# Fetching expert numbers in groups of four for the expert-weight loads on the SP queue

A Trainium2 kernel in raw Bass, reviewed for correctness before it was run.

## The reference

~~~python
import numpy as np
import jax
import jax.numpy as jnp
def _softmax(x, axis=-1):
    return jax.nn.softmax(x, axis=axis)
def _gelu(x):
    return jax.nn.gelu(x, approximate=True)
def _silu(x):
    return jax.nn.silu(x)
def _sigmoid(x):
    return jax.nn.sigmoid(x)
def _layernorm(x, axis=-1, eps=1e-05):
    m = jnp.mean(x, axis=axis, keepdims=True)
    v = jnp.var(x, axis=axis, keepdims=True)
    return (x - m) / jnp.sqrt(v + eps)
def _scatter_add(tgt, idx, src, axis=0):
    return tgt.at[idx].add(src)
def _segment_sum(src, seg, n):
    return jax.ops.segment_sum(src, seg, n)
kernel_name = 'mk_vit_tower_cls_d1_tok_img512_r4_df463e'
def setup_inputs(seed: int=0):
    np.random.seed(seed)
    _w = jnp.asarray
    def _rec_inputs():
        import jax
        import jax.numpy as jnp
        _rk = jax.random.key(seed)
        x = -0.000392918 + 0.999932 * jax.random.normal(jax.random.fold_in(_rk, 1), (16, 1, 128, 128), jnp.float32)
        cls_tok = 0.02 * jax.random.normal(jax.random.fold_in(_rk, 5), (1, 1, 128), jnp.float32)
        return (x, cls_tok)
    x, cls_tok = _rec_inputs()
    def _L0_tok_setup():
        import math
        import jax, jax.numpy as jnp
        import numpy as np
        PW = PH = 16
        EMB = 128
        HID = 128
        B, H, W = (64, 128, 128)
        L = H // PW * (W // PH)
        SIGMA_ZERO = 0.1
        def _f_noise(x):
            return jnp.sign(x) * jnp.sqrt(jnp.abs(x))
        def _noisy_linear(x, w, b, sw, sb, eps_in, eps_out):
            ei = _f_noise(eps_in)
            eo = _f_noise(eps_out)
            w_n = w + sw * (eo[:, None] * ei[None, :])
            b_n = b + sb * eo
            return x @ w_n.T + b_n
        def _unfold_patches(x):
            b = x.shape[0]
            p = x.reshape(b, H // PW, PW, W // PH, PH)
            p = p.transpose(0, 1, 3, 2, 4)
            return p.reshape(b, L, PW * PH)
        def _pos_encoding(x):
            pos = jnp.arange(L, dtype=jnp.float32)[:, None]
            div = jnp.exp(jnp.arange(0, EMB, 2, dtype=jnp.float32) * (-math.log(10000.0) / EMB))
            ang = pos * div
            pe = jnp.stack([jnp.sin(ang), jnp.cos(ang)], axis=-1).reshape(L, EMB)
            return x + pe[None, :, :]
        key = jax.random.key(seed)
        ks = jax.random.split(key, 12)
        in_f = PW * PH
        sig = SIGMA_ZERO / math.sqrt(in_f)
        bnd1 = 1.0 / math.sqrt(in_f)
        bnd3 = 1.0 / math.sqrt(HID)
        u = lambda k, shape, bnd: jax.random.uniform(k, shape, jnp.float32, -bnd, bnd)
        return {'inputs': jax.random.normal(ks[0], (B, 1, H, W), jnp.float32), 'W1_w': u(ks[1], (HID, in_f), bnd1), 'W1_b': u(ks[2], (HID,), bnd1), 'W1_sw': jnp.full((HID, in_f), sig, jnp.float32), 'W1_sb': jnp.full((HID,), sig, jnp.float32), 'W2_w': u(ks[3], (HID, in_f), bnd1), 'W2_b': u(ks[4], (HID,), bnd1), 'W2_sw': jnp.full((HID, in_f), sig, jnp.float32), 'W2_sb': jnp.full((HID,), sig, jnp.float32), 'W3_w': u(ks[5], (EMB, HID), bnd3), 'W3_b': u(ks[6], (EMB,), bnd3), 'eps_in1': jax.random.normal(ks[7], (in_f,), jnp.float32), 'eps_out1': jax.random.normal(ks[8], (HID,), jnp.float32), 'eps_in2': jax.random.normal(ks[9], (in_f,), jnp.float32), 'eps_out2': jax.random.normal(ks[10], (HID,), jnp.float32)}
    _L0_tok_all = _L0_tok_setup()
    _L0_tok_in = {k: v for k, v in _L0_tok_all.items() if k in ('W1_w', 'W1_b', 'W1_sw', 'W1_sb', 'W2_w', 'W2_b', 'W2_sw', 'W2_sb', 'W3_w', 'W3_b', 'eps_in1', 'eps_out1', 'eps_in2', 'eps_out2')}
    del _L0_tok_all
    def _L0_attn_setup():
        import jax, jax.numpy as jnp
        import numpy as np
        EPS = 1e-08
        def _cum_mean(t):
            n = t.shape[-1]
            denom = jnp.arange(1, n + 1, dtype=t.dtype)
            return jnp.cumsum(t, axis=-1) / denom
        key = jax.random.key(seed)
        ks = jax.random.split(key, 4)
        b, n, dim, h = (2, 512, 128, 8)
        x = jax.random.normal(ks[0], (b, n, dim), dtype=jnp.float32)
        w_qkv = jax.random.normal(ks[1], (dim, 3 * dim), dtype=jnp.float32) * dim ** (-0.5)
        w_out = jax.random.normal(ks[2], (dim, dim), dtype=jnp.float32) * dim ** (-0.5)
        b_out = jnp.zeros((dim,), dtype=jnp.float32)
        norm_g = jnp.ones((1, h, 1, 1), dtype=jnp.float32)
        norm_b = jnp.zeros((1, h, 1, 1), dtype=jnp.float32)
        return {'x': x, 'w_qkv': w_qkv, 'w_out': w_out, 'b_out': b_out, 'norm_g': norm_g, 'norm_b': norm_b}
    _L0_attn_all = _L0_attn_setup()
    _L0_attn_in = {k: v for k, v in _L0_attn_all.items() if k in ('w_qkv', 'w_out', 'b_out', 'norm_g', 'norm_b')}
    del _L0_attn_all
    def _L0_ffn_setup():
        import jax, jax.numpy as jnp
        import numpy as np
        K = 2
        EPS = 1e-06
        def _layernorm(x, gamma, beta):
            mu = jnp.mean(x, axis=-1, keepdims=True)
            var = jnp.mean(jnp.square(x - mu), axis=-1, keepdims=True)
            return (x - mu) * jax.lax.rsqrt(var + EPS) * gamma + beta
        key = jax.random.key(seed)
        ks = jax.random.split(key, 5)
        B, S, D, F, E = (8, 512, 128, 512, 8)
        x = jax.random.normal(ks[0], (B, S, D), dtype=jnp.float32)
        router_w = jax.random.normal(ks[1], (D, E), dtype=jnp.float32) * 0.02
        w1 = jax.random.normal(ks[2], (E, D, F), dtype=jnp.float32) * 0.02
        b1 = jnp.zeros((E, F), dtype=jnp.float32)
        w2 = jax.random.normal(ks[3], (E, F, D), dtype=jnp.float32) * 0.02
        b2 = jnp.zeros((E, D), dtype=jnp.float32)
        gamma = jnp.ones((E, D), dtype=jnp.float32)
        beta = jnp.zeros((E, D), dtype=jnp.float32)
        return {'x': x, 'router_w': router_w, 'w1': w1, 'b1': b1, 'w2': w2, 'b2': b2, 'gamma': gamma, 'beta': beta}
    _L0_ffn_all = _L0_ffn_setup()
    _L0_ffn_in = {k: v for k, v in _L0_ffn_all.items() if k in ('router_w', 'w1', 'b1', 'w2', 'b2', 'gamma', 'beta')}
    del _L0_ffn_all
    return {'x': x, 'cls_tok': cls_tok, 'L0_tok_W1_w': _L0_tok_in['W1_w'], 'L0_tok_W1_b': _L0_tok_in['W1_b'], 'L0_tok_W1_sw': _L0_tok_in['W1_sw'], 'L0_tok_W1_sb': _L0_tok_in['W1_sb'], 'L0_tok_W2_w': _L0_tok_in['W2_w'], 'L0_tok_W2_b': _L0_tok_in['W2_b'], 'L0_tok_W2_sw': _L0_tok_in['W2_sw'], 'L0_tok_W2_sb': _L0_tok_in['W2_sb'], 'L0_tok_W3_w': _L0_tok_in['W3_w'], 'L0_tok_W3_b': _L0_tok_in['W3_b'], 'L0_tok_eps_in1': _L0_tok_in['eps_in1'], 'L0_tok_eps_out1': _L0_tok_in['eps_out1'], 'L0_tok_eps_in2': _L0_tok_in['eps_in2'], 'L0_tok_eps_out2': _L0_tok_in['eps_out2'], 'L0_attn_w_qkv': _L0_attn_in['w_qkv'], 'L0_attn_w_out': _L0_attn_in['w_out'], 'L0_attn_b_out': _L0_attn_in['b_out'], 'L0_attn_norm_g': _L0_attn_in['norm_g'], 'L0_attn_norm_b': _L0_attn_in['norm_b'], 'L0_ffn_router_w': _L0_ffn_in['router_w'], 'L0_ffn_w1': _L0_ffn_in['w1'], 'L0_ffn_b1': _L0_ffn_in['b1'], 'L0_ffn_w2': _L0_ffn_in['w2'], 'L0_ffn_b2': _L0_ffn_in['b2'], 'L0_ffn_gamma': _L0_ffn_in['gamma'], 'L0_ffn_beta': _L0_ffn_in['beta']}
def reference(x, cls_tok, L0_tok_W1_w, L0_tok_W1_b, L0_tok_W1_sw, L0_tok_W1_sb, L0_tok_W2_w, L0_tok_W2_b, L0_tok_W2_sw, L0_tok_W2_sb, L0_tok_W3_w, L0_tok_W3_b, L0_tok_eps_in1, L0_tok_eps_out1, L0_tok_eps_in2, L0_tok_eps_out2, L0_attn_w_qkv, L0_attn_w_out, L0_attn_b_out, L0_attn_norm_g, L0_attn_norm_b, L0_ffn_router_w, L0_ffn_w1, L0_ffn_b1, L0_ffn_w2, L0_ffn_b2, L0_ffn_gamma, L0_ffn_beta):
    import jax
    import jax.numpy as jnp
    def _L0_tok_ref(inputs, W1_w, W1_b, W1_sw, W1_sb, W2_w, W2_b, W2_sw, W2_sb, W3_w, W3_b, eps_in1, eps_out1, eps_in2, eps_out2):
        import math
        import jax, jax.numpy as jnp
        import numpy as np
        PW = PH = 16
        EMB = 128
        HID = 128
        B, H, W = (64, 128, 128)
        L = H // PW * (W // PH)
        SIGMA_ZERO = 0.1
        def _f_noise(x):
            return jnp.sign(x) * jnp.sqrt(jnp.abs(x))
        def _noisy_linear(x, w, b, sw, sb, eps_in, eps_out):
            ei = _f_noise(eps_in)
            eo = _f_noise(eps_out)
            w_n = w + sw * (eo[:, None] * ei[None, :])
            b_n = b + sb * eo
            return x @ w_n.T + b_n
        def _unfold_patches(x):
            b = x.shape[0]
            p = x.reshape(b, H // PW, PW, W // PH, PH)
            p = p.transpose(0, 1, 3, 2, 4)
            return p.reshape(b, L, PW * PH)
        def _pos_encoding(x):
            pos = jnp.arange(L, dtype=jnp.float32)[:, None]
            div = jnp.exp(jnp.arange(0, EMB, 2, dtype=jnp.float32) * (-math.log(10000.0) / EMB))
            ang = pos * div
            pe = jnp.stack([jnp.sin(ang), jnp.cos(ang)], axis=-1).reshape(L, EMB)
            return x + pe[None, :, :]
        x = _unfold_patches(inputs)
        g = _noisy_linear(x, W1_w, W1_b, W1_sw, W1_sb, eps_in1, eps_out1)
        x_gate = g * jnp.tanh(jax.nn.softplus(g))
        x_inner = _noisy_linear(x, W2_w, W2_b, W2_sw, W2_sb, eps_in2, eps_out2)
        x = x_gate * x_inner
        x = x @ W3_w.T + W3_b
        return _pos_encoding(x)
    def _L0_attn_ref(x, w_qkv, w_out, b_out, norm_g, norm_b):
        import jax, jax.numpy as jnp
        import numpy as np
        EPS = 1e-08
        def _cum_mean(t):
            n = t.shape[-1]
            denom = jnp.arange(1, n + 1, dtype=t.dtype)
            return jnp.cumsum(t, axis=-1) / denom
        b, n, dim = x.shape
        h = norm_g.shape[1]
        d = dim // h
        scale = dim ** (-0.5)
        qkv = (x @ w_qkv).reshape(b, n, 3, h, d).transpose(2, 0, 3, 1, 4)
        q, k, v = (qkv[0], qkv[1], qkv[2])
        dots = jnp.einsum('bhid,bhjd->bhij', q, k) * scale
        causal_mask = jnp.triu(jnp.ones((n, n), dtype=bool), k=1)
        dots = jnp.where(causal_mask, 0.0, dots)
        mu = jnp.diagonal(_cum_mean(dots), axis1=-2, axis2=-1)[..., None]
        t = dots - mu
        s = jnp.diagonal(_cum_mean(t * t), axis1=-2, axis2=-1)[..., None]
        normed = t * jax.lax.rsqrt(s + EPS)
        attn = normed * norm_g + norm_b
        attn = jnp.where(causal_mask, 0.0, attn)
        out = jnp.einsum('bhij,bhjd->bhid', attn, v)
        out = out.transpose(0, 2, 1, 3).reshape(b, n, dim)
        return out @ w_out + b_out
    def _L0_ffn_ref(x, router_w, w1, b1, w2, b2, gamma, beta):
        import jax, jax.numpy as jnp
        import numpy as np
        K = 2
        EPS = 1e-06
        def _layernorm(x, gamma, beta):
            mu = jnp.mean(x, axis=-1, keepdims=True)
            var = jnp.mean(jnp.square(x - mu), axis=-1, keepdims=True)
            return (x - mu) * jax.lax.rsqrt(var + EPS) * gamma + beta
        B, S, D = x.shape
        E = w1.shape[0]
        xf = x.reshape(-1, D)
        logits = xf @ router_w
        gate_vals, idx = jax.lax.top_k(logits, K)
        gates = jax.nn.softmax(gate_vals, axis=-1)
        out = jnp.zeros_like(xf)
        for e in range(E):
            h = jax.nn.relu(xf @ w1[e] + b1[e]) @ w2[e] + b2[e]
            y = _layernorm(xf + h, gamma[e], beta[e])
            w = jnp.sum(jnp.where(idx == e, gates, 0.0), axis=-1)
            out = out + w[:, None] * y
        return out.reshape(B, S, D)
    h = _L0_tok_ref(x, L0_tok_W1_w, L0_tok_W1_b, L0_tok_W1_sw, L0_tok_W1_sb, L0_tok_W2_w, L0_tok_W2_b, L0_tok_W2_sw, L0_tok_W2_sb, L0_tok_W3_w, L0_tok_W3_b, L0_tok_eps_in1, L0_tok_eps_out1, L0_tok_eps_in2, L0_tok_eps_out2)
    h = jnp.concatenate([jnp.broadcast_to(cls_tok, (h.shape[0], 1, h.shape[2])), h], axis=1)
    h = h + _L0_attn_ref(_layernorm(h, axis=-1), L0_attn_w_qkv, L0_attn_w_out, L0_attn_b_out, L0_attn_norm_g, L0_attn_norm_b)
    h = h + _L0_ffn_ref(_layernorm(h, axis=-1), L0_ffn_router_w, L0_ffn_w1, L0_ffn_b1, L0_ffn_w2, L0_ffn_b2, L0_ffn_gamma, L0_ffn_beta)
    return h
_drawn_inputs = setup_inputs
def setup_inputs(seed=0):
    import zlib
    import numpy as np
    out = dict(_drawn_inputs(seed))
    spreads = {'L0_tok_W1_sw': (0.0062500000931322575, 0.6),
     'L0_tok_W1_sb': (0.0062500000931322575, 0.6),
     'L0_tok_W2_sw': (0.0062500000931322575, 0.6),
     'L0_tok_W2_sb': (0.0062500000931322575, 0.6),
     'L0_attn_b_out': (0.0, 0.471),
     'L0_attn_norm_g': (1.0, 0.2),
     'L0_attn_norm_b': (0.0, 0.1),
     'L0_ffn_b1': (0.0, 0.8),
     'L0_ffn_b2': (0.0, 2.0),
     'L0_ffn_gamma': (1.0, 0.6),
     'L0_ffn_beta': (0.0, 0.8)}
    factors = {'L0_tok_W1_b': 2.892,
     'L0_tok_W2_b': 2.876,
     'L0_ffn_router_w': 3.45,
     'L0_ffn_w1': 8.0,
     'L0_ffn_w2': 8.0}
    for name, (base, spread) in spreads.items():
        noise = np.random.default_rng([zlib.crc32(name.encode()), seed]).standard_normal(out[name].shape)
        drawn = base * np.exp(spread * noise) if base else spread * noise
        out[name] = jnp.asarray(drawn.astype(out[name].dtype))
    for name, factor in factors.items():
        out[name] = (out[name] * factor).astype(out[name].dtype)
    return out
~~~

## The kernel before

This version passed the check below.

Parts that the change does not touch are left out, as marked.

~~~python
import math
from contextlib import ExitStack
import numpy as np
import concourse.bass as bass
from concourse import mybir
F32 = mybir.dt.float32
I32 = mybir.dt.int32
U32 = mybir.dt.uint32
ALU = mybir.AluOpType
ACT = mybir.ActivationFunctionType
AX = mybir.AxisListType
P = 128
IMAGES, SIDE, PATCH = 16, 128, 16
GRID = SIDE // PATCH
PATCHES = GRID * GRID
TOKENS = IMAGES * PATCHES
FEATURES = PATCH * PATCH
HALVES = FEATURES // P
TILES = TOKENS // P
CLS = TILES // 2
NT = TILES + 1
BANK = 512
CHUNKS = TOKENS // BANK
CT = TILES // CHUNKS
HEADS, HD = 8, 16
HP = HEADS // 2
KEYS = PATCHES + 1
GROUPS = 4
VW = 2 * HD + 2
GT = TILES // GROUPS
GI = IMAGES // GROUPS
EXPERTS, HIDDEN = 8, 512
FT = HIDDEN // P
CHUNK_AT = [0, CLS + 1]
ROUTED = [(0, CLS + 1), (CLS + 1, CLS + 1 + CT // 2), (CLS + 1 + CT // 2, NT)]
PARTS = len(ROUTED)
PART_AT, PART_T = [0, CLS + 1, CLS + 1 + CT // 2], [CT, CT // 2, CT // 2]
PATCH_TILE = [0, CT, CT + CT // 2]
PIECES = [(0, 2), (2, CLS + 1), (CLS + 1, CLS + 3), (CLS + 3, NT)]
PIECE_AT = [0, 2, CLS + 1, CLS + 3]
K = 2
SEG = NT
ROW = P + 3
SLOTS = (K * (TOKENS + 1) + EXPERTS * (P - 1)) // P
LOCAL = 3
SENT = SLOTS - LOCAL
NOWHERE = 16384
SKIP = 1 << 20
PACK = HIDDEN + FT + 2 * P
NW, AHEAD, FIRST_ROWS, ROW_SEMS = 10, 5, 8, 13
LN1_EPS, LN2_EPS, ATT_EPS, MOE_EPS = 1e-5, 1e-5, 1e-8, 1e-6
EXP_CAP = 16384.0
NOISE_COLS = [("w", 4 * P), ("sw", 4 * P), ("ei", 4), ("eo_row", 2 * P), ("eo_col", 2), ("b", 2), ("sb", 2)]
BODY_COLS = [("w3T", P), ("b3", P), ("pos", P), ("ident", P), ("cls", P), ("wq", P), ("wk", P), ("wv", P),
# ... lines 55 to 62 left out
NOISE_AT, NOISE_W = columns(NOISE_COLS)
BODY_AT, BODY_W = columns(BODY_COLS)
def vit_tower(nc, patches, noise, body, b1, w1b1, w2, gb2, out):
    ctx = ExitStack()
    with ctx:
        def sb(name, shape, dtype=F32):
            return ctx.enter_context(nc.sbuf_tensor(name, shape, dtype))
        def sem(name):
            return ctx.enter_context(nc.semaphore(name))
        rows = nc.dram_tensor("rows", ((EXPERTS * SEG + 1) * P, ROW), F32, kind="Internal").ap()
        back = nc.dram_tensor("back", (P * K * NT, P), F32, kind="Internal").ap()
        pack = nc.dram_tensor("pack", (P, EXPERTS, PACK), F32, kind="Internal").ap()
# ... lines 75 to 79 left out
        NFW = NF1 - NF0
# ... lines 81 to 88 left out
        D = sb("D", [P, GROUPS, HP, GI, PATCHES])
        SQ = sb("SQ", [P, GROUPS, HP, GI, PATCHES])
# ... lines 91 to 126 left out
        pick = sb("pick", [P, 2])
        gb_tmp = sb("gb_tmp", [P, 2, HP, 2])
        gb_row = sb("gb_row", [P, 2, HEADS])
        tab = sb("tab", [P, P])
        E1 = NT * EXPERTS
        mu = sb("mu", [P, GROUPS, GT * HP, 2])
        m2 = sb("m2", [P, GROUPS, GT * HP, 2])
        ss = sb("ss", [P, GROUPS, GT * HP, 2])
        sd = sb("sd", [P, GROUPS, GT * HP, 2])
        rs = sb("rs", [P, GROUPS, GT * HP, 2])
        rg = sb("rg", [P, GROUPS, GT * HP, 2])
        mg = sb("mg", [P, GROUPS, GT * HP, 2])
        cf = sb("cf", [P, GROUPS, GT * HP, 2])
        att_eps = sb("att_eps", [P, 1])
        normed = [sb(f"normed{b}", [P, GT * P]) for b in range(2)]
        shifted = [sb(f"shifted{b}", [P, GT * P]) for b in range(2)]
        mixed = [sb(f"mixed{b}", [P, GT, P]) for b in range(2)]
        oT = xT_oT[:, 0:TOKENS]
        acc = sb("acc", [P, NT, P])
        x2k = sb("x2k", [P, NT, K, ROW])
        x2 = x2k[:, :, 0, 0:P]
        x2T = last_parts[:, 2 * TOKENS:3 * TOKENS]
        x2T_cls = sb("x2T_cls", [P, 1])
        blank = sb("blank", [P, SEG, ROW])
        ones = sb("ones", [P, P])
        upto = sb("upto", [P, P])
        seg_at = sb("seg_at", [P, EXPERTS])
        thr = sb("thr", [P, NT])
        slot = sb("slot", [P, SLOTS])
        iota = sb("iota", [P, NT, EXPERTS])
        keep = [sb(f"keep{c}", [P, EXPERTS, b - a]) for c, (a, b) in enumerate(ROUTED)]
        beta_sel = sb("beta_sel", [P, NT, P])
        lg = sb("lg", [P, NT, EXPERTS])
        top = sb("top", [P, NT, 8])
        top_at = sb("top_at", [P, NT, 8], U32)
        top_atf = sb("top_atf", [P, NT, K])
        dlt = sb("dlt", [P, NT])
        ex = sb("ex", [P, NT])
        den = sb("den", [P, NT])
        hot = sb("hot", [P, K, NT, EXPERTS])
        chosen = [sb(f"chosen{c}", [P, EXPERTS, b - a]) for c, (a, b) in enumerate(ROUTED)]
        upto_tile = [sb(f"upto_tile{c}", [P, EXPERTS, b - a]) for c, (a, b) in enumerate(ROUTED)]
        place = sb("place", [P, NT, EXPERTS])
        hot_place = sb("hot_place", [P, K, NT, EXPERTS])
        place_k = sb("place_k", [P, K, NT])
        row_at = sb("row_at", [P, K, NT], U32)
        over = sb("over", [P, EXPERTS, NT])
        tiles_of = sb("tiles_of", [P, EXPERTS])
        tiles_upto = sb("tiles_upto", [P, EXPERTS])
        spare = sb("spare", [P, EXPERTS])
        past = sb("past", [P, SLOTS, EXPERTS - 1])
        expert_f = sb("expert_f", [P, SLOTS])
        skipped = sb("skipped", [P, SLOTS, EXPERTS - 1])
        tile_f = sb("tile_f", [P, SLOTS])
        expert_of = sb("expert_of", [P, 32], I32)
        tile_of = sb("tile_of", [P, 32], I32)
        gate_k = sb("gate_k", [P, K, NT, EXPERTS])
        gate = sb("gate", [P, NT, EXPERTS])
        gateT = sb("gateT", [P, P])
        moe_eps = sb("moe_eps", [P, 1])
        w2_all = sb("w2_all", [P, EXPERTS, FT, P])
        V_BANK = [6, 7, 2, 3]
        Q_BANK, K_BANK, XN_BANK = [0, 0], [1, 1], [6, 3]
        WARM, KEEP_WARM, REWARM = 16, [11, 10, 4, 8], 10
        TABLES = 7 + PARTS
        X2_BANK, LG_BANK, RANK_BANK, COUNT_BANK, GATE_BANK = [5, 0, 4], [7, 1, 5], [2, 3, 6], 0, 7
        LN_TILES = [(CLS, CLS + 1), (0, CT), (CLS + 1, NT)]
        GROUP_AT = [CHUNK_AT[g // 2] + GT * (g % 2) for g in range(GROUPS)]
        LN2_TILES = [(CLS, CLS + 1)] + [(a, a + GT) for a in GROUP_AT]
        D_flat = D[:, :, :, :, :].rearrange("p g h i k -> p (g h i k)")
        packed = [(D_flat, last_parts)[b % 2][:, b // 2 * PACK:(b // 2 + 1) * PACK] for b in range(NW)]
        token_cols = SQ_flat[:, K * NT * P:(K + 1) * NT * P]
        picks = [x for x in (xT_oT[:, 0:NT * P], xn[:, :, :].rearrange("p t d -> p (t d)"), h[:, :, :].rearrange("p t d -> p (t d)"))]
        SUM_BANK = [0, 1, 4]
        back_sb = SQ_flat[:, 0:K * NT * P].rearrange("p (k t d) -> p k t d", k=K, d=P)
        xg = [sb(f"xg{b}", [P, ROW]) for b in range(SLOTS)]
        xgT = [sb(f"xgT{b}", [P, P]) for b in range(2)]
        hid = [sb(f"hid{b}", [P, FT, P]) for b in range(2)]
        xgb = [sb(f"xgb{b}", [P, P]) for b in range(3)]
        y = [sb(f"y{b}", [P, P]) for b in range(2)]
        u = [sb(f"u{b}", [P, P]) for b in range(2)]
        kTm_flat = kTm[:, :, :, :].rearrange("p i a r -> p (i a r)")
        z = [(kTm_flat, gT)[b // 16][:, b % 16 * P:(b % 16 + 1) * P] for b in range(SLOTS)]
        yst = [sb(f"yst{b}", [P, 6]) for b in range(2)]
        ymv = [sb(f"ymv{b}", [P, 2]) for b in range(2)]
        ysd = [sb(f"ysd{b}", [P, 1]) for b in range(2)]
        yrs = [sb(f"yrs{b}", [P, 1]) for b in range(2)]
        yg = [sb(f"yg{b}", [P, 1]) for b in range(2)]
        ps = ctx.enter_context(nc.psum_tensor("ps", [P, 8, BANK], F32))
        def nz(name):
            a, b = NOISE_AT[name]
            return noise_sb[:, a:b]
        def bd(name, rows=P):
            a, b = BODY_AT[name]
            return body_sb[0:rows, a:b]
        def fz(name):
            a, b = NOISE_AT[name]
            return f_noise[:, a - NF0:b - NF0]
        ident = bd("ident")
        factors_in, noise_in, body_in, patches_in = sem("factors_in"), [sem("noise_in0"), sem("noise_in1")], sem("body_in"), [sem("patches_in0"), sem("patches_in1")]
        back_blank = sem("back_blank")
        w2_loaded, blank_set, rows_blank = sem("w2_loaded"), sem("blank_set"), sem("rows_blank")
        f_parts, f_done, w_done, b_done = sem("f_parts"), sem("f_done"), sem("w_done"), sem("b_done")
        f_abs_done = sem("f_abs_done")
        consts_set, pow_const = sem("consts_set"), sem("pow_const")
        gate_ps, inner_ps = sem("gate_ps"), sem("inner_ps")
        gate_read, exp_done, mish_dve, gn_done, gT_done = (
            sem("gate_read"), sem("exp_done"), sem("mish_dve"), sem("gn_done"), sem("gT_done"))
        recip_steps = sem("recip_steps")
        h_ps, h_done = sem("h_ps"), sem("h_done")
        ln_stats, ln_sd, ln_rstd = sem("ln_stats"), sem("ln_sd"), sem("ln_rstd")
        xn_done, xnT_ps, xnT_done = sem("xn_done"), sem("xnT_ps"), sem("xnT_done")
        q_ps, k_ps, v_ps, cls_ps = sem("q_ps"), sem("k_ps"), sem("v_ps"), sem("cls_ps")
        q_done, k_done, v_done, cls_done = sem("q_done"), sem("k_done"), sem("v_done"), sem("cls_done")
        neg_set, vb_zero, pick_zero, after_iota, after_set, tab_set = (
            sem("neg_set"), sem("vb_zero"), sem("pick_zero"), sem("after_iota"), sem("after_set"), sem("tab_set"))
        head_set, head_row = sem("head_set"), sem("head_row")
        scores_ps, D_done, squared, o_ps, sums_ps, vsum_ps = (
            sem("scores_ps"), sem("D_done"), sem("squared"), sem("o_ps"), sem("sums_ps"), sem("vsum_ps"))
        head_steps, ss_done, sd_done, mixed_done, oT_ps, oT_done = (
            sem("head_steps"), sem("ss_done"), sem("sd_done"), sem("mixed_done"), sem("oT_ps"), sem("oT_done"))
        proj_ps, acc_done = sem("proj_ps"), sem("acc_done")
        ln2_stats, ln2_sd, ln2_rstd, x2_done = sem("ln2_stats"), sem("ln2_sd"), sem("ln2_rstd"), sem("x2_done")
        x2T_ps, x2T_done = sem("x2T_ps"), sem("x2T_done")
        x2T_cls_done, x2_twice = sem("x2T_cls_done"), sem("x2_twice")
        logits_ps, lg_done, topped, top_index, top_cast = (
            sem("logits_ps"), sem("lg_done"), sem("topped"), sem("top_index"), sem("top_cast"))
        dlt_done, exp_gate, den_done, gate_set = sem("dlt_done"), sem("exp_gate"), sem("den_done"), sem("gate_set")
        hot_done, chosen_done, upto_done, place_ps = sem("hot_done"), sem("chosen_done"), sem("upto_done"), sem("place_ps")
        place_done, place_k_done, row_at_done = sem("place_done"), sem("place_k_done"), sem("row_at_done")
        count_steps, slots_done = sem("count_steps"), sem("slots_done")
        gate_k_done, gates_done = sem("gate_k_done"), sem("gates_done")
        gateT_ps, gateT_done, beta_sel_done, beta_ps, base_done = (
            sem("gateT_ps"), sem("gateT_done"), sem("beta_sel_done"), sem("beta_ps"), sem("base_done"))
        zeros_set = sem("zeros_set")
        packed_up, tables_set, upto_set = sem("packed_up"), sem("tables_set"), sem("upto_set")
        dispatched, cls_dispatched = sem("dispatched"), sem("cls_dispatched")
        xg_loaded = [sem(f"xg_loaded{b}") for b in range(ROW_SEMS + LOCAL)]
        pack_loaded = [sem(f"pack_loaded{b}") for b in range(NW)]
        xgT_ps, xgT_done, xgb_done = sem("xgT_ps"), sem("xgT_done"), sem("xgb_done")
        hid_ps, hid_done = sem("hid_ps"), sem("hid_done")
        y_ps, y_done, y_stats, y_var, y_sd, y_rs, y_gain, u_done, z_done = (
            sem("y_ps"), sem("y_done"), sem("y_stats"), sem("y_var"), sem("y_sd"), sem("y_rs"), sem("y_gain"),
            sem("u_done"), sem("z_done"))
        z_sent = sem("z_sent")
        token_cols_set, picked, picked_sums = sem("token_cols_set"), sem("picked"), sem("picked_sums")
        back_in, picks_added, first_added, both_added, stored = (
            [sem(f"back_in{n}") for n in range(len(PIECES))], sem("picks_added"), sem("first_added"), sem("both_added"), sem("stored"))
        bn1_done, bn2_done = sem("bn1_done"), sem("bn2_done")
        def noise_weights(x):
            return x.rearrange("p (s k n) -> p s k n", s=2, k=2)
        def store_stripe(queue, n, b):
            queue.dma_start(out[4 * n + b:4 * (n + 1):2, 1:KEYS, :].rearrange("t r d -> r t d"),
                            acc[PATCHES * b:PATCHES * (b + 1), PIECE_AT[n]:PIECE_AT[n] + 2, :]).then_inc(stored, 16)
        def row_sem(j):
            return j if j < ROW_SEMS else j - ROW_SEMS if j < SENT else ROW_SEMS + j - SENT
        def row_loads(j):
            return 2 if ROW_SEMS <= j < SENT else 1
        def load_rows(queue, j, tile_j):
            queue.wait_ge(cls_dispatched, 16 * K)
            queue.wait_ge(dispatched, 16 * K * TILES)
            if row_loads(j) > 1:
                queue.wait_ge(xg_loaded[row_sem(j)], 16)
            queue.dma_start(xg[j][:, :], rows.rearrange("(t p) d -> t p d", p=P)[bass.ds(tile_j, 1), :, :]
                            .rearrange("a p d -> (a p) d")).then_inc(xg_loaded[row_sem(j)], 16)
        def load_back(queue, n):
            a, b = PIECES[n]
            queue.wait_ge(z_sent, 16 * SENT)
            queue.dma_start(back_sb[:, :, a:b, :], back.rearrange("(p k t) d -> p k t d", k=K, t=NT)[:, :, a:b, :]
                            ).then_inc(back_in[n], 16)
        block = ctx.enter_context(nc.Block())
        @block.sync
        def _(sp):
            sp.dma_start(noise_sb[:, NF0:NOISE_W], noise[:, NF0:NOISE_W]).then_inc(factors_in, 16)
            for k in range(2):
                sp.dma_start(noise_weights(noise_sb[:, 0:NF0])[:, :, k, :], noise_weights(noise[:, 0:NF0])[:, :, k, :]).then_inc(noise_in[k], 16)
                sp.dma_start(xT[:, k, :, :], patches[:, k, :, :]).then_inc(patches_in[k], 16)
            sp.dma_start(body_sb[:, :], body).then_inc(body_in, 16)
            sp.dma_start(w2_all[:, :, :, :], w2).then_inc(w2_loaded, 16)
            sp.wait_ge(w2_loaded, 16)
            sp.wait_ge(blank_set, 2)
            for e in range(EXPERTS):
                sp.dma_start(rows[0:EXPERTS * SEG * P, :].rearrange("(e p r) d -> e p (r d)", e=EXPERTS, p=P)[e],
                             blank[:, :, :].rearrange("p r d -> p (r d)")).then_inc(rows_blank, 16)
            sp.dma_start(rows[EXPERTS * SEG * P:(EXPERTS * SEG + 1) * P, :], blank[:, 0, :]).then_inc(rows_blank, 16)
            sp.wait_ge(zeros_set, 1)
            sp.dma_start(back.rearrange("(p n) d -> p n d", p=P), zeros[:, :].unsqueeze(1).to_broadcast([P, K * NT, P])).then_inc(back_blank, 16)
            sp.dma_start(pack[:, :, 0:HIDDEN + FT], w1b1).then_inc(packed_up, 16)
            sp.dma_start(pack[:, :, HIDDEN + FT:PACK],
                         gb2.rearrange("e g d -> e (g d)").unsqueeze(0).to_broadcast([P, EXPERTS, 2 * P])).then_inc(packed_up, 16)
            sp.wait_ge(packed_up, 32)
            sp.wait_ge(rows_blank, 16 * (EXPERTS + 1))
            sp.wait_ge(tables_set, TABLES)
            sp.wait_ge(row_at_done, 1)
            sp.wait_ge(gate_set, 1)
            sp.wait_ge(x2_twice, 1)
            for k in range(K):
                row_k = sp.value_load(row_at[0:1, k, CLS:CLS + 1], min_val=0, max_val=EXPERTS * SEG * P - 1)
                sp.dma_start(rows[bass.ds(row_k, 1), :], x2k[0:1, CLS, k, :]).then_inc(cls_dispatched, 16)
            sp.wait_ge(slots_done, 2)
            def load_pack(j):
                expert_j = sp.value_load(expert_of[0:1, j:j + 1], min_val=0, max_val=EXPERTS - 1)
                if j >= NW:
                    sp.wait_ge(u_done, j - NW + 1)
                sp.dma_start(packed[j % NW], pack[:, bass.ds(expert_j, 1), :].rearrange("p a n -> p (a n)")
                             ).then_inc(pack_loaded[j % NW], 16)
            for j in range(AHEAD):
                load_pack(j)
            for j in range(AHEAD, SLOTS):
                if j + FIRST_ROWS - AHEAD < SENT:
                    tile_j = sp.value_load(tile_of[0:1, j + FIRST_ROWS - AHEAD:j + FIRST_ROWS - AHEAD + 1],
                                           min_val=0, max_val=EXPERTS * SEG)
                    load_rows(sp, j + FIRST_ROWS - AHEAD, tile_j)
                if AHEAD < j <= AHEAD + LOCAL:
                    local = SENT + j - AHEAD - 1
                    tile_j = sp.value_load(tile_of[0:1, local:local + 1], min_val=0, max_val=EXPERTS * SEG)
                    load_rows(sp, local, tile_j)
                load_pack(j)
            load_back(sp, 0)
            load_back(sp, 2)
            for n in range(len(PIECES)):
                sp.wait_ge(both_added, n + 1)
                store_stripe(sp, n, 0)
                if n == 1:
                    sp.dma_start(out[:, 0:1, :].rearrange("t r d -> r t d"),
                                 acc[0:1, CLS:CLS + 1, :].to_broadcast([1, IMAGES, P])).then_inc(stored, 16)
            sp.wait_ge(stored, 16 * (2 * len(PIECES) + 1))
        @block.gpsimd
        def _(pool):
            nc.gpsimd.memset(e_base[:, :], math.e).then_inc(pow_const, 1)
            nc.gpsimd.iota(after_raw[:, :], [[1, PATCHES]], 0, -1, allow_small_or_imprecise_dtypes=True).then_inc(after_iota, 1)
            nc.gpsimd.iota(n_raw[:, :], [[0, 1]], 2, 1, allow_small_or_imprecise_dtypes=True).then_inc(after_iota, 1)
            nc.gpsimd.memset(vb[:, :, :, :], 0.0).then_inc(vb_zero, 1)
            nc.gpsimd.memset(blank[:, :, :], 0.0).then_inc(blank_set, 1)
            nc.gpsimd.iota(x2k[:, :, :, P].bitcast(U32), [[1, NT], [NT, K]], 0, K * NT).then_inc(tables_set, 1)
            nc.gpsimd.iota(x2k[:, :, :, P + 2], [[P, NT], [0, K]], 0, 1, allow_small_or_imprecise_dtypes=True).then_inc(tables_set, 1)
            nc.gpsimd.iota(upto[:, :], [[1, P]], 0, -1, allow_small_or_imprecise_dtypes=True).then_inc(upto_set, 1)
            nc.gpsimd.iota(seg_at[:, :], [[SEG * P, EXPERTS]], -NOWHERE, 0, allow_small_or_imprecise_dtypes=True).then_inc(tables_set, 1)
            nc.gpsimd.iota(thr[:, :], [[P, NT]], 0, 0, allow_small_or_imprecise_dtypes=True).then_inc(tables_set, 1)
            nc.gpsimd.iota(slot[:, :], [[1, SLOTS]], 0, 0, allow_small_or_imprecise_dtypes=True).then_inc(tables_set, 1)
            nc.gpsimd.iota(iota[:, :, :], [[0, NT], [1, EXPERTS]], 0, 0, allow_small_or_imprecise_dtypes=True).then_inc(upto_set, 1)
            nc.gpsimd.memset(ones[:, :], 1.0).then_inc(tables_set, 1)
            for c in range(PARTS):
                nc.gpsimd.memset(keep[c][:, :, :], 1.0).then_inc(upto_set, 1)
            pool.wait_ge(upto_set, 2 + PARTS)
            nc.gpsimd.tensor_scalar(upto[:, :], upto[:, :], 0.0, -1.0, ALU.is_gt, ALU.add).then_inc(tables_set, 1)
            for c in range(PARTS):
                nc.gpsimd.memset(keep[c][:, :, 0:1], 0.0).then_inc(tables_set, 1)
            pool.wait_ge(blank_set, 1)
            nc.gpsimd.memset(blank[:, :, P:P + 1].bitcast(U32), SKIP).then_inc(blank_set, 1)
            pool.wait_ge(pow_const, 1)
            def dispatch(t, c):
                pool.wait_ge(row_at_done, c + 1)
                pool.wait_ge(gate_set, c + 1)
                pool.wait_ge(x2_twice, c + 1)
                for k in range(K):
                    nc.gpsimd.indirect_dma_start(
                        rows, bass.IndirectOffsetOnAxis(ap=row_at[:, k, t:t + 1], axis=0), x2k[:, t, k, :], None,
                        bounds_check=EXPERTS * SEG * P - 1, oob_is_err=False).then_inc(dispatched, 16)
            pool.wait_ge(rows_blank, 16 * (EXPERTS + 1))
            pool.wait_ge(tables_set, TABLES)
            pool.wait_ge(dlt_done, 1)
            nc.gpsimd.tensor_tensor(ex[:, ROUTED[0][0]:ROUTED[0][1]], e_base[:, ROUTED[0][0]:ROUTED[0][1]], dlt[:, ROUTED[0][0]:ROUTED[0][1]],
                                    ALU.pow).then_inc(exp_gate, 1)
            dispatch(0, 0)
            dispatch(1, 0)
            dispatch(2, 0)
            dispatch(3, 0)
            dispatch(CLS + 1, 1)
            dispatch(CLS + 2, 1)
            dispatch(CLS + 3, 2)
            dispatch(CLS + 4, 2)
            pool.wait_ge(sums_ps, GROUPS)
            nc.gpsimd.iota(token_cols, [[1, NT * P]], 0, 0, allow_small_or_imprecise_dtypes=True).then_inc(token_cols_set, 1)
            pool.wait_ge(back_blank, 16)
            def with_bias(j):
                pool.wait_ge(xg_loaded[row_sem(j)], 16 * row_loads(j))
                pool.wait_ge(pack_loaded[j % NW], 16 * (j // NW + 1))
                if j >= 3:
                    pool.wait_ge(y_done, j - 2)
                nc.gpsimd.tensor_tensor(xgb[j % 3][:, :], xg[j][:, 0:P], packed[j % NW][:, HIDDEN + FT + P:PACK],
                                        ALU.add).then_inc(xgb_done, 1)
            def send(j):
                pool.wait_ge(z_done, j + 1)
                nc.gpsimd.indirect_dma_start(
                    back, bass.IndirectOffsetOnAxis(ap=xg[j][:, P:P + 1].bitcast(U32), axis=0), z[j], None,
                    bounds_check=P * K * NT - 1, oob_is_err=False).then_inc(z_sent, 16)
            for j in range(SLOTS):
                with_bias(j)
                if 2 <= j < SENT + 2:
                    send(j - 2)
        @block.scalar
        def _(act):
            act.wait_ge(zeros_set, 1)
            nc.scalar.activation(table_scrap[:, 0:1], zeros[:, 0:1], ACT.Sqrt)
            act.wait_ge(factors_in, 16)
            nc.scalar.activation(f_sign[:, :], noise_sb[:, NF0:NF1], ACT.Sign).then_inc(f_parts, 1)
            act.wait_ge(f_abs_done, 1)
            nc.scalar.activation(f_root[:, :], f_abs[:, :], ACT.Sqrt).then_inc(f_parts, 1)
            nc.scalar.activation(table_scrap[:, 1:2], zeros[:, 0:1], ACT.Exp)
            def gate_parts(c):
                sl = slice(c * BANK, (c + 1) * BANK)
                act.wait_ge(gate_ps, c + 1)
                nc.scalar.activation(e_sb[:, sl], ps[:, 2 * c, :], ACT.Exp, bias=b_noisy[:, 0:1]).then_inc(exp_done, 1)
                nc.scalar.activation(g_sb[:, sl], ps[:, 2 * c, :], ACT.Identity, bias=b_noisy[:, 0:1]
                                     ).then_inc(gate_read, 1)
            act.wait_ge(b_done, 1)
            gate_parts(0)
            gate_parts(1)
            nc.scalar.activation(table_scrap[:, 2:3], zeros[:, 0:1], ACT.Sqrt)
            act.wait_ge(zeros_set, 5)
            def norm_deviation(n):
                a, b = LN_TILES[n]
                act.wait_ge(ln_stats, n + 1)
                nc.scalar.activation(ln_dev[:, a:b], mv[:, a:b, 1], ACT.Sqrt, bias=ln_eps[:, 0:1]).then_inc(ln_sd, 1)
            def norm2_deviation(n):
                a, b = LN2_TILES[n]
                act.wait_ge(ln2_stats, n + 1)
                nc.scalar.activation(ln_dev[:, a:b], mv[:, a:b, 1], ACT.Sqrt, bias=ln_eps[:, 1:2]).then_inc(ln2_sd, 1)
            norm_deviation(0)
            norm_deviation(1)
            act.wait_ge(xnT_ps, 1)
            nc.scalar.copy(xnT_cls[:, :], ps[:, 7, 0:1]).then_inc(xnT_done, 1)
            nc.scalar.activation(neg_cls[:, :], ps[:, 7, 0:1], ACT.Copy, scale=-1.0).then_inc(neg_set, 1)
            act.wait_ge(cls_ps, 1)
            nc.scalar.activation(v_cls_b[:, :], ps[:, 7, 2:3], ACT.Copy, scale=bd("b_col")).then_inc(cls_done, 1)
            nc.scalar.copy(q_cls[:, :], ps[:, 7, 1:2]).then_inc(cls_done, 1)
            act.wait_ge(cls_done, 1)
            act.wait_ge(tables_set, TABLES)
            nc.scalar.activation(v_rep[:, :], ones[:, :], ACT.Copy, scale=v_cls_b[:, 0:1]).then_inc(cls_done, 1)
            def copy_norm(c):
                act.wait_ge(xnT_ps, c + 2)
                act.wait_ge(neg_set, 1)
                nc.scalar.activation(xsT[:, 8 * c:8 * (c + 1), :, :],
                                     ps[:, XN_BANK[c], :].rearrange("p (i r) -> p i r", r=PATCHES).unsqueeze(2).to_broadcast([P, 8, 2, PATCHES]),
                                     ACT.Identity, bias=neg_cls[:, 0:1]).then_inc(xnT_done, 1)
            def copy_q(c):
                act.wait_ge(q_ps, c + 1)
                act.wait_ge(cls_done, 2)
                nc.scalar.activation(qT[:, 8 * c:8 * (c + 1), :], ps[:, Q_BANK[c], :].rearrange("p (i r) -> p i r", r=PATCHES),
                                     ACT.Identity, bias=q_cls[:, 0:1]).then_inc(q_done, 1)
            def copy_k(c):
                act.wait_ge(k_ps, c + 1)
                for a in range(2):
                    nc.scalar.activation(kTm[:, 8 * c:8 * (c + 1), a, :],
                                         ps[:, K_BANK[c], :].rearrange("p (i r) -> p i r", r=PATCHES), ACT.Copy,
                                         scale=bd("par_scaled")[:, a:a + 1]).then_inc(k_done, 1)
            def copy_v(g):
                act.wait_ge(v_ps, g + 1)
                act.wait_ge(after_set, 8)
                for a in range(2):
                    rows64 = slice(PATCHES * a, PATCHES * (a + 1))
                    nc.scalar.copy(
                        vb[rows64, g * GI:(g + 1) * GI, :, HD * a:HD * (a + 1)].rearrange("p i h d -> p (i h) d"),
                        ps[rows64, V_BANK[g], :].rearrange("p (n e d) -> p n e d", e=2, d=HD)[:, :, a, :]).then_inc(v_done, 1)
            def square(g):
                act.wait_ge(D_done, g + 1)
                nc.scalar.activation(SQ[:, g, :, :, :], D[:, g, :, :, :], ACT.Square).then_inc(squared, 1)
            def root(g):
                act.wait_ge(ss_done, g + 1)
                act.wait_ge(zeros_set, 5)
                nc.scalar.activation(sd[:, g, :, :], ss[:, g, :, :], ACT.Sqrt, scale=bd("inv_n"), bias=att_eps[:, 0:1]
                                     ).then_inc(sd_done, 1)
            def copy_oT(g):
                act.wait_ge(oT_ps, g + 1)
                nc.scalar.copy(oT[:, g * GT * P:(g + 1) * GT * P], ps[:, 4 + g % 2, GT * P:2 * GT * P]).then_inc(oT_done, 1)
            def copy_norm2(c):
                a = PATCH_TILE[c] * P
                act.wait_ge(x2T_ps, c + 2)
                nc.scalar.copy(x2T[:, a:a + PART_T[c] * P], ps[:, X2_BANK[c], 0:PART_T[c] * P]).then_inc(x2T_done, 1)
            def exp_gates(c):
                a, b = ROUTED[c]
                act.wait_ge(dlt_done, c + 1)
                nc.scalar.activation(ex[:, a:b], dlt[:, a:b], ACT.Exp).then_inc(exp_gate, 1)
            def twice(c):
                a, b = ROUTED[c]
                act.wait_ge(x2_done, b)
                nc.scalar.copy(x2k[:, a:b, 1, 0:P], x2k[:, a:b, 0, 0:P]).then_inc(x2_twice, 1)
            copy_norm(0)
            copy_q(0)
            copy_k(0)
            copy_v(0)
            square(0)
            copy_v(1)
            norm2_deviation(0)
            norm_deviation(2)
            square(1)
            root(0)
            copy_norm(1)
            root(1)
            copy_q(1)
            copy_oT(0)
            copy_k(1)
            copy_v(2)
            copy_oT(1)
            norm2_deviation(1)
            copy_v(3)
            norm2_deviation(2)
            act.wait_ge(x2T_ps, 1)
            nc.scalar.copy(x2T_cls[:, :], ps[:, LG_BANK[0], BANK - 1:BANK]).then_inc(x2T_cls_done, 1)
            copy_norm2(0)
            square(2)
# ... lines 529 to 550 left out
            act.wait_ge(slots_done, 2)
            first_tiles = [act.value_load(tile_of[0:1, j:j + 1], min_val=0, max_val=EXPERTS * SEG) for j in range(FIRST_ROWS)]
            for j in range(FIRST_ROWS):
                load_rows(act, j, first_tiles[j])
# ... lines 555 to 581 left out
        def _(dve):
# ... lines 583 to 638 left out
            Q = BANK // 4
# ... lines 640 to 833 left out
            def slot_tiles():
# ... lines 835 to 854 left out
                step(7)
                nc.vector.tensor_copy(expert_of[:, 0:SLOTS], expert_f[:, :]).then_inc(slots_done, 1)
                nc.vector.tensor_reduce(tile_f[:, :], skipped[:, :, :], AX.X, ALU.add).then_inc(count_steps, 1)
                step(8)
# ... lines 859 to 959 left out
        def _(pe):
# ... lines 961 to 1205 left out
            def second_product(j):
                expert_j = pe.value_load(expert_of[0:1, j:j + 1], min_val=0, max_val=EXPERTS - 1)
                if j >= 2:
                    pe.wait_ge(y_done, j - 1)
                for f in range(FT):
                    pe.wait_ge(hid_done, FT * j + f + 1)
                    last = mm(ps[:, 6 + j % 2, 0:P], hid[j % 2][:, f, :],
                              w2_all[:, bass.ds(expert_j, 1), f, :].rearrange("p a n -> p (a n)"),
                              start=(f == 0), stop=(f == FT - 1))
                last.then_inc(y_ps, 1)
# ... lines 1216 to 1238 left out
def constants():
# ... lines 1240 to 1248 left out
    return {"sel": sel.astype(f), "eye": np.tile(np.eye(EXPERTS, dtype=f).reshape(1, -1), (P, 1)), "pos": np.tile(pe, (2, 1)), "ident": np.eye(P, dtype=f), "mask": mask.astype(f),
            "inv_n": (1.0 / (row + 2.0))[:, None].astype(f), "par_scaled": (par * float(P) ** -0.5).astype(f),
            "par": par.astype(f), "iota": np.tile(np.arange(EXPERTS, dtype=f), (P, 1))}
# ... lines 1252 to 1258 left out
def kernel(**inputs):
# ... lines 1260 to 1278 left out
    body = pack(BODY_COLS, dict(
# ... lines 1280 to 1282 left out
        beta_rep=np.tile(a["L0_ffn_beta"], (TILES + 1, 1)), gamma_rows=np.tile(a["L0_ffn_gamma"], (TILES + 1, 1)),
        b2_rows=np.tile(a["L0_ffn_b2"], (TILES + 1, 1)),
# ... lines 1285 to 1296 left out
    args = [nc.dram_tensor(k, v.shape, mybir.dt.from_np(v.dtype), kind="ExternalInput").ap()
            for k, v in arrays.items()]
    out = nc.dram_tensor("out", (IMAGES, KEYS, P), F32, kind="ExternalOutput").ap()
# ... lines 1300 to 1303 left out
~~~

## The change

The SP queue loads one packed block of first-layer weights, biases and gamma per routed slot, and needs that slot's expert number in a register to address it. Instead of one register load per slot, the change reads four consecutive entries of `expert_of` in one call on every fourth slot and keeps the four values in `expert_next`. The next three slots take theirs from that list. This is meant to remove most of the small SBUF-to-register loads of expert numbers, and their latency, from the path that issues the weight DMAs.

~~~diff
--- before.py
+++ after.py
@@ -323,10 +323,13 @@
             for k in range(K):
                 row_k = sp.value_load(row_at[0:1, k, CLS:CLS + 1], min_val=0, max_val=EXPERTS * SEG * P - 1)
                 sp.dma_start(rows[bass.ds(row_k, 1), :], x2k[0:1, CLS, k, :]).then_inc(cls_dispatched, 16)
             sp.wait_ge(slots_done, 2)
+            expert_next = []
             def load_pack(j):
-                expert_j = sp.value_load(expert_of[0:1, j:j + 1], min_val=0, max_val=EXPERTS - 1)
+                if j % 4 == 0:
+                    expert_next[:] = nc.values_load_multi_w_load_instructions(expert_of[0:1, j:j + 4], engines=(mybir.EngineType.SP,), min_val=0, max_val=EXPERTS - 1)[1]
+                expert_j = expert_next[j % 4]
                 if j >= NW:
                     sp.wait_ge(u_done, j - NW + 1)
                 sp.dma_start(packed[j % NW], pack[:, bass.ds(expert_j, 1), :].rearrange("p a n -> p (a n)")
                              ).then_inc(pack_loaded[j % NW], 16)
~~~

## The check

The check is the build for the chip, then a run in the instruction-level simulator with its race detector on. The run must end, and the outputs must be finite and agree with the reference within bounds. The ways it can end:

A. it passes
B. a data race: two accesses to the same memory (SBUF, PSUM or DRAM) that nothing orders, a PSUM bank conflict among them
C. a semaphore race: a wait that different increments can meet, or an increment or clear that is not ordered with a wait and can change what the wait sees
D. deadlock or hang: instructions wait on each other for ever, whether the build finds the cycle, the simulator stops, or the run times out
E. NaN or inf turns up in an output or on the way
F. wrong values: finite, but they differ from the reference by more than the check allows
G. a read of memory that was never written or still holds another tile's data, or an access out of bounds
H. the build refuses the kernel: no space, an operand or instruction that the hardware rules do not allow, or a check of the builder such as low-precision accumulation
I. the chip stops the program with an error

## The review, before the run

**Slot arithmetic.** `TOKENS` is 16 · 64 = 1024. `SLOTS = (K * (TOKENS + 1) + EXPERTS * (P - 1)) // P` is (2050 + 1016) // 128 = 3066 // 128 = 23. `SENT` is 20. `load_pack` runs for j = 0..4 and then for j = 5..22, in order.

**Grouping.** The refill condition `j % 4 == 0` holds at j = 0, 4, 8, 12, 16 and 20. Each refill reads columns j to j+3, and `expert_next[j % 4]` picks column j. The list survives from the first Python loop into the second: j = 4 refills in the first, and j = 5 uses index 1 in the second. The expert chosen for every real slot is correct.

**The last group (least trusted).** At j = 20 the call reads `expert_of[0:1, 20:24]`, columns 20, 21, 22 and 23. The allocation `expert_of = sb("expert_of", [P, 32], I32)` is wide enough, so the slice is legal at build.

The only visible writer is `nc.vector.tensor_copy(expert_of[:, 0:SLOTS], expert_f[:, :])`, which fills columns 0..22. Column 23 has no visible writer:
- The Pool block is shown whole and its memsets do not touch `expert_of`.
- `TABLES = 7 + PARTS` is fully used up by the Pool iotas, `ones`, `upto` and `keep`.
- `slots_done` is awaited at 2, which fits one copy for `expert_of` and one for `tile_of`.
- A DVE memset in the omitted lines would close the gap, but nothing shown suggests one.

The old code read `expert_of[0:1, j:j + 1]` with j at most 22, so it never met that column.

The fourth value is never used for a DMA, because there is no j = 23. The load itself still reads never-written SBUF, which the simulator has filled with a NaN pattern. As int32 that is outside 0..7, while the call states `min_val=0, max_val=EXPERTS - 1` for all four values. Either the unwritten read or the range check on the fourth register should stop the run at j = 20. It passes only if that check is not emitted and the unwritten read goes unnoticed.

**Ordering of the read.** `sp.wait_ge(slots_done, 2)` precedes every `load_pack`, so columns 0..22 have landed. No later writer of `expert_of` is shown, so reading four columns early adds no race.

**Packed buffers.** `sp.wait_ge(u_done, j - NW + 1)` still guards reuse of `packed[j % NW]` with NW = 10. The refill is placed before that wait but touches only `expert_of`, so it is harmless.

**Semaphores.** `pack_loaded[j % NW]` still gains 16 per slot. Pool's `16 * (j // NW + 1)` matches: buffers 0..2 reach 48 and the others 32. Reuse waits on `u_done`, so two loads of one buffer are not in flight together. No increment or wait count changes.

**Deadlock.** The DMA order on SP is the same as before: row load, local row load, then pack load. No new wait was added.

**Registers.** Up to three expert values stay live across the `tile_j` loads, three more than before. ACT already holds `FIRST_ROWS` = 8 values in `first_tiles`, so exhaustion on SP is unlikely. The `engines=(mybir.EngineType.SP,)` tuple and the `[1]` index fit a call that returns load instructions and values. A refusal over the shape of the multi-load remains a small chance.

**Other consumers.** PE still does its own `pe.value_load(expert_of[0:1, j:j + 1], ...)` in `second_product`, unchanged and within columns 0..22.

**Numerics.** The DMA contents are identical, so no value changes.

Chances: A 20%, B 1%, C 1%, D 2%, E 1%, F 2%, G 63%, H 6%, I 4%.

Forecast: G

## The result

The version read memory that it had not written, or went out of bounds.

~~~text
RuntimeError: Attempt to read data for sbuf tensor expert_of (id: 106) accessed memory that's partially uninitialized
~~~

## The repair

A later version passed the same check. Against the failing version:

~~~diff
--- before.py
+++ after.py
@@ -321,19 +321,19 @@
             sp.wait_ge(gate_set, 1)
             sp.wait_ge(x2_twice, 1)
             for k in range(K):
                 row_k = sp.value_load(row_at[0:1, k, CLS:CLS + 1], min_val=0, max_val=EXPERTS * SEG * P - 1)
                 sp.dma_start(rows[bass.ds(row_k, 1), :], x2k[0:1, CLS, k, :]).then_inc(cls_dispatched, 16)
             sp.wait_ge(slots_done, 2)
             expert_next = []
             def load_pack(j):
                 if j % 4 == 0:
-                    expert_next[:] = nc.values_load_multi_w_load_instructions(expert_of[0:1, j:j + 4], engines=(mybir.EngineType.SP,), min_val=0, max_val=EXPERTS - 1)[1]
+                    expert_next[:] = nc.values_load_multi_w_load_instructions(expert_of[0:1, j:min(j + 4, SLOTS)], engines=(mybir.EngineType.SP,), min_val=0, max_val=EXPERTS - 1)[1]
                 expert_j = expert_next[j % 4]
                 if j >= NW:
                     sp.wait_ge(u_done, j - NW + 1)
                 sp.dma_start(packed[j % NW], pack[:, bass.ds(expert_j, 1), :].rearrange("p a n -> p (a n)")
                              ).then_inc(pack_loaded[j % NW], 16)
             for j in range(AHEAD):
                 load_pack(j)
             for j in range(AHEAD, SLOTS):
                 if j + FIRST_ROWS - AHEAD < SENT:
~~~

## Why

**The fault.** The new line in `load_pack` reads a fixed four columns whenever `j % 4 == 0`:

`expert_next[:] = nc.values_load_multi_w_load_instructions(expert_of[0:1, j:j + 4], ...)[1]`

The number of slots is not a multiple of four. `SLOTS = (K * (TOKENS + 1) + EXPERTS * (P - 1)) // P` gives (2050 + 1016) // 128 = 23.

The refills happen at j = 0, 4, 8, 12, 16 and 20. The first five read columns 0..19. The sixth, at j = 20, reads `expert_of[0:1, 20:24]`, which is columns 20, 21, 22 and 23.

The tile is allocated wider than it is filled. `expert_of = sb("expert_of", [P, 32], I32)` has 32 columns, so the slice is in range and the build accepts it. The writer is `nc.vector.tensor_copy(expert_of[:, 0:SLOTS], expert_f[:, :]).then_inc(slots_done, 1)`, which fills columns 0..22 only.

Column 23 is therefore still unwritten when SP reads it. Three of the four columns hold data and one does not, which fits the tool's words: "accessed memory that's partially uninitialized" for `expert_of`. No wait can help: `sp.wait_ge(slots_done, 2)` orders SP after the copy, but the copy does not cover that column.

The fourth value is dead. Index 3 of the last group would belong to j = 23, and the loop ends at j = 22. The stop comes from the read itself, not from a wrong weight block.

**The repair.** One expression changes: `j:j + 4` becomes `j:min(j + 4, SLOTS)`. At j = 0, 4, 8, 12 and 16 the upper bounds are 4, 8, 12, 16 and 20, all below 23, so those five reads are unchanged. At j = 20 the bound becomes 23 and the read covers columns 20..22.

Since the repair alters only that trip and the repaired version passed, the two results together place the fault at j = 20, although the message names no trip.

This is a cure, not a silencing. The kernel no longer touches the unwritten column, and nothing needed it. `expert_next` then has three entries, and j = 20, 21 and 22 use indices 0, 1 and 2. A zero memset of `expert_of`, ordered before the copy, would also remove the unwritten read, at the price of an extra instruction, whatever wait the ordering needs, and a useless load (not run).

The indexing `expert_next[j % 4]`, the `u_done` wait, the pack DMA and the semaphore counts are the same in the failing and the repaired version. They have no part in the fault.

**Not settled.** The runs do not show whether the call emits one load or several. They do not show whether the stated range, `min_val=0, max_val=EXPERTS - 1`, would also have objected to the stray value, because the unwritten read stopped the run first. They give no timing for the change.

## On a chip

Probably no harm to the results: on a chip column 23 would hold whatever bytes were left in SBUF, and the code never uses that fourth value to address a DMA. If the load call emits a runtime check of `min_val` and `max_val`, a stray value could trip it, and nothing shown settles that. This rests on the kernel's code alone.

## The review in hindsight

The review was right, and the deciding step was setting the last group's bounds against the writer's extent. It worked out `SLOTS` as 23, listed the refills up to j = 20, and wrote that the call "reads `expert_of[0:1, 20:24]`, columns 20, 21, 22 and 23". It then put this beside the copy into `expert_of[:, 0:SLOTS]`.

It did not take the 32-column allocation as proof of safety. It said that the width makes the slice legal at build, and went on to ask who fills column 23. It also noted that the fourth value is unused, which kept it from forecasting wrong values.

It left open whether the unwritten read or the range check would stop the run. The message shows that the unwritten read came first. Its caution about a possible memset in the omitted DVE lines was fair, and the result shows that column 23 had no write before the read. There is no real flaw to name.

## What to carry to other kernels

When single-element reads are turned into fixed-width groups, divide the count by the width and work out the last group's bounds. Compare those bounds with the range the writer fills, not with the size of the allocation: a tile rounded up to a larger size lets the slice build while its tail is still unwritten. A value that is loaded and never used is still a read, and the simulator stopped on it here because its memory was unwritten. Clamp the last group to the true count, as the version that passed does.
